# Graph network layers with relational messages, routed experts and tree weights

A Trainium2 kernel in raw Bass, and a series of changes to it. Each change is traced through the code, then its result is given.

In the relational stage the sync engine loads the relation weights in turn into the two buffers `RW[:, b]`, PE multiplies the transposed features by them into PSUM banks `3 * b` to `3 * b + 2`, and the scalar and vector engines copy the result into `XW[:, b]`. The sync engine stores each `XW[:, b]` to `relation_table`, and the Pool engine then gathers one table row per edge into `RING`, from which the scalar engine fills `MSG`. PE sums the messages per destination tile with one-hot matrices that the vector engine builds in `OHG`. The stage runs for two layers of four passes over two buffers, ordered by explicit counting semaphores: `rw_in{b}`, `rel_mm{b}`, `xw_copied{b}` and `xw_stored{b}`. Expert and tree layers later stream their weights through rotating buffers under the same kind of counts.

## The inputs

The reference program's inputs, by name, type and shape:

~~~text
x: float32 [625, 256]
src: int32 [10000]
dst: int32 [10000]
edge_attr_64: float32 [10000, 64]
edge_type_8: int32 [10000]
edge_weight: float32 [10000]
L0_gnn_W1: float32 [8, 256, 256]
L0_gnn_self_w1: float32 [256, 256]
L0_gnn_b1: float32 [256]
L0_gnn_W2: float32 [8, 256, 256]
L0_gnn_self_w2: float32 [256, 256]
L0_gnn_b2: float32 [256]
L0_ffn_Wg: float32 [256, 8]
L0_ffn_bg: float32 [8]
L0_ffn_W1: float32 [8, 256, 512]
L0_ffn_b1: float32 [8, 512]
L0_ffn_W2: float32 [8, 512, 256]
L0_ffn_b2: float32 [8, 256]
L1_gnn_weight: float32 [4, 256, 256]
L1_gnn_bias: float32 [256]
L1_ffn_W_fx: float32 [256, 512]
L1_ffn_b_fx: float32 [512]
L1_ffn_W_x: float32 [256, 512]
L1_ffn_b_x: float32 [512]
L1_ffn_W_slice: float32 [64, 64]
L1_ffn_b_slice: float32 [64]
L1_ffn_W_q: float32 [64, 64]
L1_ffn_W_k: float32 [64, 64]
L1_ffn_W_v: float32 [64, 64]
L1_ffn_W_out: float32 [512, 256]
L1_ffn_b_out: float32 [256]
L1_ffn_temperature: float32 [1, 8, 1, 1]
L2_gnn_W: float32 [256, 256]
L2_gnn_b: float32 [256]
L2_ffn_gate_w: float32 [256, 16]
L2_ffn_gate_b: float32 [16]
L2_ffn_w1: float32 [16, 256, 512]
L2_ffn_b1: float32 [16, 512]
L2_ffn_w2: float32 [16, 512, 256]
L2_ffn_b2: float32 [16, 256]
L2_ffn_gamma: float32 [256]
L2_ffn_beta: float32 [256]
L3_gnn_weight: float32 [320, 256]
L3_gnn_bias: float32 [256]
L3_ffn_w1s: float32 [255, 256]
L3_ffn_b1s: float32 [255]
L3_ffn_w2s: float32 [255, 256, 256]
L3_ffn_b2s: float32 [255, 256]
~~~

## The kernel

This version passes the check below. Parts that the changes do not touch are left out, as marked.

~~~python
from contextlib import ExitStack
import concourse.bass as bass
from concourse import mybir
F32 = mybir.dt.float32
BF16 = mybir.dt.bfloat16
F16 = mybir.dt.float16
I32 = mybir.dt.int32
U32 = mybir.dt.uint32
ALU = mybir.AluOpType
ACT = mybir.ActivationFunctionType
AX = mybir.AxisListType
N = 625
D = 256
P = 125
NT = N // P
KD = D // 128
E = 10000
CH = E // P
PAIRS = CH // 2
R = 8
FE = 64
HD = 64
HP = 4
HID = 512
MH = HID // 128
E0, E2 = 8, 16
NODES = 255
DEPTH = 8
SLOTS = 8
EPS = 1e-5
HALF = (313, 312)
def build(nc, a, out, stop=99):
    v, pe, act, pool, sp = nc.vector, nc.tensor, nc.scalar, nc.gpsimd, nc.sync
    table = nc.dram_tensor("relation_table", (R * N, D), F32).ap()
    with ExitStack() as ctx:
        def sb(name, shape, dt=F32):
            return ctx.enter_context(nc.sbuf_tensor(name, shape, dt))
        sems = {}
        def sem(name):
            if name not in sems:
                sems[name] = ctx.enter_context(nc.semaphore(name))
            return sems[name]
        PS = ctx.enter_context(nc.psum_tensor("PS", [128, 8, 512], F32))
        X = sb("X", [P, NT, D])
        XN = sb("XN", [P, NT, D])
        XT = sb("XT", [128, KD, N])
        XNk = XN[:].rearrange("p t (f k) -> p t k f", k=KD)
        C = sb("C", [P, NT, N])
        CW = sb("CW", [P, NT, N])
        CT = sb("CT", [P, NT, N])
        AET = sb("AET", [FE, N])
# ... lines 52 to 56 left out
        EF = sb("EF", [P, 4, CH])
        GI = sb("GI", [P, CH], I32)
# ... lines 59 to 99 left out
        M = sb("M", [P, NT, E2])
        MT = sb("MT", [E2, N])
        ARENA = 25000
# ... lines 103 to 117 left out
        MSG = view(0, [P, CH, D])
        RING = view(20480, [P, 2, SLOTS, D])
        EA = view(0, [P, CH, FE])
        AE = view(5120, [P, NT, FE])
# ... lines 122 to 124 left out
        TH = view(6700, [1, 3, NT, PAIRS])
# ... lines 126 to 133 left out
        OHS = view(9800, [P, 2, 626], BF16)
        OHB = view(10500, [P, 2, 4, 126], BF16)
        OHF = view(11100, [P, 2, P])
        iot = view(12000, [P, N], I32)
        RW = view(13000, [128, 2, KD, D])
        XW = view(14100, [P, 2, NT, D])
        OHG = view(24576, [P, 2, P])
        W1 = view(0, [128, 2, KD, HID])
        W2 = view(2048, [128, 2, MH, D])
        HT = view(4096, [128, 2, MH, N])
        Y = view(0, [P, 4, NT, D])
        U = view(5120, [P, NT, D])
        S1 = view(6400, [P, NT, D])
        S2 = view(7680, [P, NT, D])
        XMT = view(0, [128, HP, N])
        FX = view(2500, [P, NT, 512])
        SW = view(5060, [P, NT, 512])
        SWT = view(7620, [128, HP, N])
        OXT = view(10120, [128, HP, N])
# ... lines 153 to 156 left out
        STT = view(13252, [128, HP, 128])
        QT = view(13764, [128, HP, 128])
        KT = view(14276, [128, HP, 128])
        VV = view(14788, [128, HP, 128])
        AT = view(15300, [128, HP, HD])
        am = view(15560, [128, 3, HP])
        ABD = view(15600, [128, HP, 128])
        ATT = view(16112, [128, HP, 128])
        OS = view(16624, [128, HP, 128])
# ... lines 166 to 170 left out
        SCO = view(1792, [P, NT, D])
        TM = view(3072, [P, NT, D])
        CO = view(4352, [P, NT, D])
        COT = view(5632, [128, 2, N])
        TU = 5
        TW = view(6900, [128, TU, KD, D])
        WEIGHTS_IN = 16 * (16 + 4 + 8 + 8)
        block = ctx.enter_context(nc.Block())
        def bank_pair(w):
            return [(w, 0, HALF[0]), (w + 1, HALF[0], N)]
        def yslot(t, base):
            return PS[0:P, base + t // 2, (t % 2) * D:(t % 2) * D + D]
        @block.sync
        def _(_sp):
            def bc(x, n=P):
                return x.partition_broadcast(n)
            def feat(w):
                return w.rearrange("(p k) n -> p k n", k=KD)
            for i, n in enumerate(("src", "dst", "edge_type_8")):
                sp.dma_start(ei[:, i, :], a[n].rearrange("(c p) -> c p", p=P)).then_inc(sem("edges_in"), 16)
            sp.dma_start(ef[:, 3, :], a["edge_weight"].rearrange("(c p) -> c p", p=P)).then_inc(sem("edges_in"), 16)
            sp.dma_start(X[:], a["x"].rearrange("(t p) d -> p t d", p=P)).then_inc(sem("x_in"), 16)
            sp.dma_start(EA, a["edge_attr_64"].rearrange("(c p) f -> p c f", p=P)).then_inc(sem("attr_in"), 16)
            sp.dma_start(b1r[0:32, 0, :], a["L0_ffn_b1"].rearrange("e (m p) -> (e m) p", p=128)).then_inc(sem("prep_in"), 16)
            sp.dma_start(b1r[0:64, 1, :], a["L2_ffn_b1"].rearrange("e (m p) -> (e m) p", p=128)).then_inc(sem("prep_in"), 16)
            sp.dma_start(bxr, a["L1_ffn_b_x"].rearrange("(m p) -> m p", p=128)).then_inc(sem("prep_in"), 16)
            sp.dma_start(w2r, a["L2_gnn_W"].rearrange("(o p) f -> p o f", p=128)).then_inc(sem("prep_in"), 16)
            loads = [
                (selfw[:, 0], feat(a["L0_gnn_self_w1"])), (selfw[:, 1], feat(a["L0_gnn_self_w2"])),
                (wg0[:], feat(a["L0_ffn_Wg"])), (wg2[:], feat(a["L2_ffn_gate_w"])),
                (wfx[:], feat(a["L1_ffn_W_fx"])), (wx[:], feat(a["L1_ffn_W_x"])),
                (wout[:], a["L1_ffn_W_out"].rearrange("(m p) n -> p m n", p=128)),
                (l3w[:], feat(a["L3_gnn_weight"][0:D, :])), (l3we[:], a["L3_gnn_weight"][D:D + FE, :]),
                (b2x0[:], a["L0_ffn_b2"]), (b2x2[:], a["L2_ffn_b2"]),
                (bfx[:], bc(a["L1_ffn_b_fx"])), (bsl[:], bc(a["L1_ffn_b_slice"])),
                (temp[:], bc(a["L1_ffn_temperature"].rearrange("a h b c -> (a h b c)"))),
                (bg0[:], bc(a["L0_ffn_bg"])), (bg2[:], bc(a["L2_ffn_gate_b"])),
            ]
            loads += [(cheb[:, k], feat(a["L1_gnn_weight"][k])) for k in range(4)]
            loads += [(bias[:, i, :], bc(a[n])) for i, n in enumerate(
                ("L0_gnn_b1", "L0_gnn_b2", "L1_gnn_bias", "L1_ffn_b_out", "L2_gnn_b",
                 "L2_ffn_gamma", "L2_ffn_beta", "L3_gnn_bias"))]
            for dst, src in loads:
                sp.dma_start(dst, src).then_inc(sem("weights_in"), 16)
            sp.wait_ge(sem("bd_zeroed"), 1)
            for i, n in enumerate(("L1_ffn_W_slice", "L1_ffn_W_q", "L1_ffn_W_k", "L1_ffn_W_v")):
                for h in range(2):
                    sp.dma_start(bd[h * HD:h * HD + HD, i, h * HD:h * HD + HD], a[n]).then_inc(sem("weights_in"), 16)
            assert 16 * (len(loads) + 8) == WEIGHTS_IN
            if stop > 0:
                for layer, n in enumerate(("L0_gnn_W1", "L0_gnn_W2")):
                    wv = a[n].rearrange("r (p k) n -> r p k n", k=KD)
                    tv = table.rearrange("(r t p) d -> r p t d", t=NT, p=P)
                    if layer:
                        sp.wait_ge(sem("msg_copied"), CH)
                        sp.wait_ge(sem("seg0_tile"), NT)
                    for b in range(2):
                        sp.dma_start(RW[:, b], wv[b]).then_inc(sem(f"rw_in{b}"), 16)
                    def store(i, b):
                        sp.wait_ge(sem(f"xw_copied{b}"), i * 2 + (layer * R + 2))
                        sp.dma_start(tv[bass.ds(i * 2 + b, 1)].rearrange("r p t d -> p (r t) d"),
                                     XW[:, b]).then_inc(sem(f"xw_stored{b}"), 16)
                    with sp.Fori(0, R // 2 - 1) as i:
                        for b in range(2):
                            store(i, b)
                            sp.dma_start(RW[:, b].rearrange("p (r k) n -> p r k n", r=1),
                                         wv[bass.ds(i * 2 + (b + 2), 1)].rearrange("r p k n -> p r k n")).then_inc(sem(f"rw_in{b}"), 16)
                    for b in range(2):
                        store(R // 2 - 1, b)
            def experts(tag, ne, w1, w2):
                w1v = a[w1].rearrange("e (p k) h -> e p k h", k=KD)
                w2v = a[w2].rearrange("e (m p) n -> e p m n", p=128)
                with sp.Fori(0, ne // 2) as i:
                    for b in range(2):
                        sp.wait_ge(sem(tag + f"w_free{b}"), i + 1)
                        sp.dma_start(W1[:, b].rearrange("p (e k) h -> p e k h", e=1),
                                     w1v[bass.ds(i * 2 + b, 1)].rearrange("e p k h -> p e k h")).then_inc(sem(tag + f"w_in{b}"), 16)
                        sp.dma_start(W2[:, b].rearrange("p (e m) h -> p e m h", e=1),
                                     w2v[bass.ds(i * 2 + b, 1)].rearrange("e p m h -> p e m h")).then_inc(sem(tag + f"w_in{b}"), 16)
            if stop > 1:
                experts("moe0_", E0, "L0_ffn_W1", "L0_ffn_W2")
            if stop > 5:
                experts("moe2_", E2, "L2_ffn_w1", "L2_ffn_w2")
            if stop > 7:
                sp.wait_ge(sem("arena_free_for_tree"), 1)
                sp.dma_start(w1r[:, 0, :], a["L3_ffn_w1s"][0:128, :]).then_inc(sem("tree_in"), 16)
                sp.dma_start(w1r[0:127, 1, :], a["L3_ffn_w1s"][128:255, :]).then_inc(sem("tree_in"), 16)
                sp.dma_start(b2s[:, 0, :], a["L3_ffn_b2s"][0:128, :]).then_inc(sem("tree_in"), 16)
                sp.dma_start(b2s[0:127, 1, :], a["L3_ffn_b2s"][128:255, :]).then_inc(sem("tree_in"), 16)
                sp.dma_start(b1s[:, 0:NODES], bc(a["L3_ffn_b1s"])).then_inc(sem("tree_in"), 16)
                tw = a["L3_ffn_w2s"].rearrange("j (p k) n -> j p k n", k=KD)
                with sp.Fori(0, NODES // TU) as i:
                    for u in range(TU):
                        sp.wait_ge(sem(f"tree_w_free{u}"), i + 1)
                        sp.dma_start(TW[:, u].rearrange("p (j k) n -> p j k n", j=1),
                                     tw[bass.ds(i * TU + u, 1)].rearrange("j p k n -> p j k n")).then_inc(sem(f"tree_w_in{u}"), 16)
            sp.wait_ge(sem("x_final"), 1)
            sp.dma_start(out.rearrange("(t p) d -> p t d", p=P), X[:]).then_inc(sem("out_stored"), 16)
            sp.wait_ge(sem("out_stored"), 16)
        @block.gpsimd
        def _(_p):
            pool.memset(ident[:], 0.0)
            pool.memset(ones[:], 1.0)
            pool.memset(zeros[:], 0.0)
            pool.memset(bd[:], 0.0)
            pool.drain().then_inc(sem("bd_zeroed"), 1)
            pool.affine_select(out=ident[:], in_=ident[:], compare_op=ALU.not_equal, fill=1.0, base=0,
                               pattern=[[-1, 128]], channel_multiplier=1)
            pool.iota(iot, pattern=[[1, N]], base=0, channel_multiplier=0)
            pool.iota(TH[:, 0].bitcast(I32), pattern=[[P, NT], [0, PAIRS]], base=0, channel_multiplier=0)
            pool.iota(TH[:, 1].bitcast(I32), pattern=[[P, NT], [0, PAIRS]], base=P, channel_multiplier=0)
            pool.iota(TH[:, 2].bitcast(I32), pattern=[[0, NT], [1, PAIRS]], base=0, channel_multiplier=0)
            pool.drain().then_inc(sem("consts"), 1)
            if stop > 0:
                pool.wait_ge(sem("edge_fields"), 1)
                for layer in range(2):
                    for b in range(2):
                        pool.wait_ge(sem(f"xw_stored{b}"), 16 * (R // 2) * (layer + 1))
                    groups = CH // (2 * SLOTS)
                    with pool.Fori(0, groups) as g:
                        for h in range(2):
                            pool.wait_ge(sem(f"slots_free{h}"), g * SLOTS + (layer * groups + 1) * SLOTS)
                            pool.tensor_copy(gis[:, h, :], GI[:, bass.ds(g * (2 * SLOTS) + h * SLOTS, SLOTS)]).then_inc(sem("idx_staged"), 1)
                            pool.wait_ge(sem("idx_staged"), g * 2 + (layer * groups * 2 + h + 1))
                            pool.sem_inc(sem("idx_seen"), 1)
                            for s in range(SLOTS):
                                pool.indirect_dma_start(
                                    out=RING[:, h, s, :], out_offset=None, in_=table,
                                    in_offset=bass.IndirectOffsetOnAxis(ap=gis[:, h, s:s + 1], axis=0),
                                ).then_inc(sem(f"gathered{h}_{s}"), 16)
        @block.scalar
        def _(_a):
            def stats(li):
                act.wait_ge(sem("var_ready"), li + 1)
                act.activation(std5[:], var5[:], ACT.Sqrt).then_inc(sem("std_ready"), 1)
            def features(fi):
                act.wait_ge(sem("xt_mm"), 3 * fi + 1)
                act.copy(XT[:, 0, 0:500], PS[:, 0, 0:500]).then_inc(sem("xt_ready"), 1)
            def edges():
                for t in range(NT):
                    act.wait_ge(sem("edge_tile_mm"), t + 1)
                    for w, dst in ((0, C), (2, CW)):
                        for b, c0, c1 in bank_pair(w):
                            act.copy(dst[:, t, c0:c1], PS[0:P, b, 0:c1 - c0])
                    act.copy(AE[:, t, :], PS[0:P, 4, 0:FE]).then_inc(sem("edge_tile_copied"), 1)
                for i in range(NT):
                    act.wait_ge(sem("ct_mm"), i + 1)
                    act.copy(CT[:, i, 0:500], PS[0:P, (i % 2) * 2, 0:500])
                    act.copy(CT[:, i, 500:N], PS[0:P, (i % 2) * 2 + 1, 0:P]).then_inc(sem("ct_copied"), 1)
                act.wait_ge(sem("aet_mm"), 1)
                act.copy(AET[:, 0:500], PS[0:FE, 4, 0:500])
                act.copy(AET[:, 500:N], PS[0:FE, 5, 0:P]).then_inc(sem("aet_copied"), 1)
                act.wait_ge(sem("degrees"), 1)
                act.activation(sc5[:, 1:4, :], sc5[:, 1:4, :], ACT.Sqrt).then_inc(sem("degree_roots"), 1)
            def relational(layer):
                with act.Fori(0, R // 2) as i:
                    for b in range(2):
                        act.wait_ge(sem(f"rel_mm{b}"), i + (layer * (R // 2) + 1))
                        act.wait_ge(sem(f"xw_stored{b}"), i * 16 + layer * (R // 2) * 16)
                        act.copy(XW[:, b, 0:2, :], PS[0:P, 3 * b, :].rearrange("p (t d) -> p t d", t=2))
                        act.copy(XW[:, b, 2:4, :], PS[0:P, 3 * b + 1, :].rearrange("p (t d) -> p t d", t=2)).then_inc(sem(f"xw_copied{b}"), 1)
                if layer == 0:
                    act.wait_ge(sem("edge_tile_mm"), NT)
                else:
                    act.wait_ge(sem("seg0_tile"), NT)
                groups = CH // (2 * SLOTS)
                with act.Fori(0, groups) as g:
                    for h in range(2):
                        for s in range(SLOTS):
                            act.wait_ge(sem(f"gathered{h}_{s}"), g * 16 + (layer * groups + 1) * 16)
                            act.copy(MSG[:, bass.ds(g * (2 * SLOTS) + (h * SLOTS + s), 1), :], RING[:, h, s:s + 1, :]).then_inc(sem("msg_copied"), 1)
                        act.drain().then_inc(sem(f"slots_free{h}"), SLOTS)
            def experts(tag, ne, func, b1off):
                with act.Fori(0, ne // 2) as i:
                    for b in range(2):
                        act.wait_ge(sem(tag + f"w_free{b}"), i + 1)
                        for m in range(MH):
                            for hf, (bank, c0, c1) in enumerate(bank_pair((m % 2) * 2)):
                                act.wait_ge(sem(tag + "hidden_mm"), i * (4 * MH) + (b * 2 * MH + 2 * m + hf + 1))
                                act.sem_inc(sem(tag + "hidden_seen"), 1)
                                act.activation(HT[:, b, m, c0:c1], PS[:, bank, 0:c1 - c0], func,
                                               bias=b1T[:, bass.ds(i * (2 * MH) + (b1off + b * MH + m), 1)]).then_inc(sem(tag + "hidden"), 1)
            if stop > 0:
                for h in range(2):
                    act.sem_inc(sem(f"slots_free{h}"), SLOTS)
            edges()
            if stop > 0:
                stats(0)
                features(0)
                relational(0)
                features(1)
                relational(1)
            if stop > 1:
                stats(1)
                features(2)
                experts("moe0_", E0, ACT.Gelu, 0)
            if stop > 2:
                stats(2)
                features(3)
            if stop > 3:
                stats(3)
                features(4)
# ... lines 373 to 398 left out
        def _(_t):
            def rows(j=0):
                return slice(j * P, j * P + P)
            def features(fi):
                for k in range(KD):
                    for t in range(NT - 1):
                        if k == 0:
                            pe.wait_ge(sem("xn_ready"), NT * fi + t + 1)
                        last = pe.transpose(PS[:, k, rows(t)], XNk[:, t, k, :], ident[0:P, 0:P])
                    last.then_inc(sem("xt_mm"), 1)
                pe.wait_ge(sem("xn_ready"), NT * fi + NT)
                for k in range(KD):
                    last = pe.transpose(PS[:, 2, rows(k)], XNk[:, NT - 1, k, :], ident[0:P, 0:P])
                last.then_inc(sem("xt_mm"), 1)
                pe.wait_ge(sem("xt_ready"), 3 * fi + 3)
            def rowprod(dst, w, t, n=None, start=True, stop_=True):
                for k in range(KD):
                    last = pe.matmul(dst, XT[:, k, rows(t)], w[:, k, :] if n is None else w[:, k, n],
                                     start=start and k == 0, stop=stop_ and k == KD - 1, skip_group_check=True)
                return last
            def edges():
# ... lines 420 to 438 left out
                for b in range(2):
                    pe.sem_inc(sem(f"oh_free{b}"), PAIRS + 1)
                for t in range(NT):
                    lo = pe.value_load(rng[0:1, 0, t:t + 1], min_val=0, max_val=PAIRS - 1)
                    hi = pe.value_load(rng[0:1, 1, t:t + 1], min_val=1, max_val=PAIRS)
                    step = pe.value_load(rng[0:1, 2, t:t + 1], min_val=0, max_val=PAIRS * (NT + 1) + 1)
                    if t:
                        pe.wait_ge(sem("edge_tile_copied"), t)
                    for w in (0, 2):
                        for bank, c0, c1 in bank_pair(w):
                            pe.matmul(PS[0:P, bank, 0:c1 - c0], zeros[0:P, 0:P], zeros[0:P, 0:c1 - c0],
                                      start=True, stop=False, skip_group_check=True)
                    pe.matmul(PS[0:P, 4, 0:FE], zeros[0:P, 0:P], zeros[0:P, 0:FE], start=True, stop=False, skip_group_check=True)
                    with pe.Fori(lo, hi) as j:
                        for b in range(2):
                            pe.wait_ge(sem(f"oh_ready{b}"), j + step)
                            for i in range(4):
                                for bank, c0, c1 in bank_pair(0 if i == 0 else 2):
                                    pe.matmul(PS[0:P, bank, 0:c1 - c0], OHB[:, b, i, 0:P], OHS[:, b, c0:c1],
                                              start=False, stop=False, skip_group_check=True)
                            pe.matmul(PS[0:P, 4, 0:FE], OHF[:, b, :], EA[:, bass.ds(j * 2 + b, 1), :],
                                      start=False, stop=False, skip_group_check=True).then_inc(sem(f"oh_free{b}"), 1)
                    for w in (0, 2):
                        for bank, c0, c1 in bank_pair(w):
                            pe.matmul(PS[0:P, bank, 0:c1 - c0], zeros[0:P, 0:P], zeros[0:P, 0:c1 - c0],
                                      start=False, stop=True, skip_group_check=True)
                    pe.matmul(PS[0:P, 4, 0:FE], zeros[0:P, 0:P], zeros[0:P, 0:FE], start=False, stop=True,
                              skip_group_check=True).then_inc(sem("edge_tile_mm"), 1)
                pe.wait_ge(sem("edge_tile_copied"), NT)
                for i in range(NT):
                    if i >= 2:
                        pe.wait_ge(sem("ct_copied"), i - 1)
                    for j in range(NT):
                        last = pe.transpose(PS[0:P, (i % 2) * 2 + j // 4, rows(j % 4)], C[:, j, rows(i)], ident[0:P, 0:P])
                    last.then_inc(sem("ct_mm"), 1)
                for j in range(NT):
                    last = pe.transpose(PS[0:FE, 4 + j // 4, rows(j % 4)], AE[:, j, :], ident[0:P, 0:P])
                last.then_inc(sem("aet_mm"), 1)
                pe.wait_ge(sem("ct_copied"), NT)
                pe.wait_ge(sem("aet_copied"), 1)
            def relational(layer):
                with pe.Fori(0, R // 2) as i:
                    for b in range(2):
                        pe.wait_ge(sem(f"rw_in{b}"), i * 16 + (layer * (R // 2) + 1) * 16)
                        pe.wait_ge(sem(f"xw_copied{b}"), i * 2 + layer * R)
                        for t in range(NT):
                            last = rowprod(yslot(t, 3 * b), RW[:, b], t)
                        last.then_inc(sem(f"rel_mm{b}"), 1)
                for b in range(2):
                    pe.wait_ge(sem(f"xw_copied{b}"), R * (layer + 1))
                for b in range(2):
                    pe.sem_inc(sem(f"seg{layer}_free{b}"), PAIRS + 1)
                for t in range(NT):
                    lo = pe.value_load(rng[0:1, 0, t:t + 1], min_val=0, max_val=PAIRS - 1)
                    hi = pe.value_load(rng[0:1, 1, t:t + 1], min_val=1, max_val=PAIRS)
                    step = pe.value_load(rng[0:1, 2, t:t + 1], min_val=0, max_val=PAIRS * (NT + 1) + 1)
                    acc = PS[0:P, t, 0:D]
                    rowprod(acc, selfw[:, layer], t, stop_=False)
                    with pe.Fori(lo, hi) as j:
                        for b in range(2):
                            pe.wait_ge(sem(f"seg{layer}_ready{b}"), j + step)
                            pe.wait_ge(sem("msg_copied"), j * 2 + (layer * CH + b + 1))
                            pe.matmul(acc, OHG[:, b, :], MSG[:, bass.ds(j * 2 + b, 1), :],
                                      start=False, stop=False, skip_group_check=True).then_inc(sem(f"seg{layer}_free{b}"), 1)
                    pe.matmul(acc, zeros[0:P, 0:P], zeros[0:P, 0:D], start=False, stop=True,
                              skip_group_check=True).then_inc(sem(f"seg{layer}_tile"), 1)
            def experts(tag, ne, wg, b2x):
                for t in range(NT):
                    last = rowprod(PS[0:P, 7, t * ne:t * ne + ne], wg, t)
                last.then_inc(sem(tag + "route_mm"), 1)
                pe.wait_ge(sem(tag + "route"), 1)
                for t in range(NT):
                    last = pe.transpose(PS[0:ne, 5 + t // 4, rows(t % 4)], M[:, t, 0:ne], ident[0:P, 0:P])
                last.then_inc(sem(tag + "route_mm"), 1)
                pe.wait_ge(sem(tag + "route"), 2)
                for t in range(NT):
                    last = pe.matmul(yslot(t, 4), MT[0:ne, rows(t)], b2x[:], start=True, stop=True)
                last.then_inc(sem(tag + "route_mm"), 1)
                for b in range(2):
                    pe.sem_inc(sem(tag + f"w_free{b}"), 1)
                with pe.Fori(0, ne // 2) as i:
                    for b in range(2):
                        pe.wait_ge(sem(tag + f"w_in{b}"), i * 32 + 32)
                        for m in range(MH):
                            for hf, (bank, c0, c1) in enumerate(bank_pair((m % 2) * 2)):
                                n = b * 2 * MH + 2 * m + hf - 3
                                if n >= 1:
                                    pe.wait_ge(sem(tag + "hidden"), i * (4 * MH) + n)
                                for k in range(KD):
                                    last = pe.matmul(PS[:, bank, 0:c1 - c0], W1[:, b, k, m * 128:m * 128 + 128], XT[:, k, c0:c1],
                                                     start=(k == 0), stop=(k == KD - 1))
                                last.then_inc(sem(tag + "hidden_mm"), 1)
                        pe.wait_ge(sem(tag + "hidden"), i * (4 * MH) + (b + 1) * 2 * MH)
# ... lines 532 to 539 left out
            def spmm(mat, rhs, i, dst, stop_=True):
                for j in range(NT):
                    last = pe.matmul(dst, mat[:, j, rows(i)], rhs(j), start=(j == 0), stop=stop_ and j == NT - 1,
                                     skip_group_check=True)
                return last
# ... lines 545 to 657 left out
            if stop > 7:
# ... lines 659 to 680 left out
                for s in range(2):
                    pe.sem_inc(sem(f"tree_added{s}"), 3)
                for u in range(TU):
                    pe.sem_inc(sem(f"tree_w_free{u}"), 1)
                with pe.Fori(0, NODES // TU) as i:
                    for u in range(TU):
# ... lines 687 to 695 left out
        def _(_v):
# ... lines 697 to 711 left out
            def features(fi):
                v.wait_ge(sem("xt_mm"), 3 * fi + 2)
                v.tensor_copy(XT[:, 1, 0:500], PS[:, 1, 0:500]).then_inc(sem("xt_ready"), 1)
                v.wait_ge(sem("xt_mm"), 3 * fi + 3)
                v.tensor_copy(XT[:, :, 500:N], PS[:, 2, 0:2 * P].rearrange("p (k n) -> p k n", k=2)).then_inc(sem("xt_ready"), 1)
            def load_range(t):
                return (v.value_load(rng[0:1, 0, t:t + 1], min_val=0, max_val=PAIRS - 1),
                        v.value_load(rng[0:1, 1, t:t + 1], min_val=1, max_val=PAIRS),
                        v.value_load(rng[0:1, 2, t:t + 1], min_val=0, max_val=PAIRS * (NT + 1) + 1))
            def edges():
# ... lines 722 to 754 left out
                def over_tiles(x):
                    return x.unsqueeze(1).to_broadcast([1, NT, PAIRS])
# ... lines 757 to 788 left out
                v.tensor_copy(w2T[:], PS[:, 3, :].rearrange("p (k o) -> p k o", k=KD))
                v.drain().then_inc(sem("prep_out"), 1)
                for b in range(2):
                    v.sem_inc(sem(f"oh_ready{b}"), PAIRS)
                for t in range(NT):
                    lo, hi, step = load_range(t)
                    own = io16[:, t * P:t * P + P]
                    with v.Fori(lo, hi) as j:
                        for b in range(2):
                            v.wait_ge(sem(f"oh_free{b}"), j + step)
                            col = bass.ds(j * 2 + b, 1)
                            v.tensor_scalar(OHS[:, b, 0:N], io16[:], EF[:, 0, col], None, ALU.is_equal)
                            v.tensor_scalar(OHB[:, b, 0, 0:P], own, EF[:, 1, col], None, ALU.is_equal)
                            for i in range(3):
                                v.tensor_scalar(OHB[:, b, i + 1, 0:P], own, EF[:, 1, col], WP3[:, i, col], ALU.is_equal, ALU.mult)
                            v.tensor_scalar(OHF[:, b, :], own, EF[:, 1, col], None, ALU.is_equal).then_inc(sem(f"oh_ready{b}"), 1)
                v.wait_ge(sem("edge_tile_copied"), NT)
                v.tensor_reduce(sc5[:, 0, :], C[:], AX.X, ALU.add)
                for t in range(NT):
                    v.tensor_tensor(OHF[:, 0, :], C[:, t, t * P:t * P + P], ident[0:P, 0:P], ALU.mult)
                    v.drain()
                    v.tensor_reduce(dg5[:, t:t + 1], OHF[:, 0, :], AX.X, ALU.add)
                    v.drain()
                v.wait_ge(sem("ct_copied"), NT)
                v.tensor_reduce(dis[:], CT[:], AX.X, ALU.add)
                v.drain()
                v.tensor_scalar(sc5[:, 1, :], dis[:], 1.0, None, ALU.add)
                v.tensor_scalar(sc5[:, 2, :], dis[:], 1.0, None, ALU.max)
                v.tensor_scalar(sc5[:, 3, :], sc5[:, 0, :], 1.0, None, ALU.max)
                v.drain().then_inc(sem("degrees"), 1)
                v.wait_ge(sem("degree_roots"), 1)
                v.reciprocal(dis[:], sc5[:, 1, :])
                v.reciprocal(nout[:], sc5[:, 2, :])
                v.reciprocal(nin[:], sc5[:, 3, :])
                v.drain()
                v.tensor_tensor(q5[:], dis[:], dis[:], ALU.mult)
                v.drain()
                v.scalar_tensor_tensor(out=q5[:], in0=dg5[:], scalar=1.0, in1=q5[:], op0=ALU.add, op1=ALU.subtract)
                v.drain()
            def relational(layer):
                with v.Fori(0, R // 2) as i:
                    for b in range(2):
                        v.wait_ge(sem(f"rel_mm{b}"), i + (layer * (R // 2) + 1))
                        v.wait_ge(sem(f"xw_stored{b}"), i * 16 + layer * (R // 2) * 16)
                        v.tensor_copy(XW[:, b, 4, :], PS[0:P, 3 * b + 2, 0:D]).then_inc(sem(f"xw_copied{b}"), 1)
                for b in range(2):
                    v.sem_inc(sem(f"seg{layer}_ready{b}"), PAIRS)
                def finish(t):
                    v.wait_ge(sem(f"seg{layer}_tile"), t + 1)
                    if layer == 0:
                        v.tensor_tensor(XN[:, t, :], PS[0:P, t, 0:D], bias[:, 0, :], ALU.add)
                        v.drain()
                        v.tensor_scalar(XN[:, t, :], XN[:, t, :], 0.0, None, ALU.max).then_inc(sem("xn_ready"), 1)
                    else:
                        v.tensor_tensor(XN[:, t, :], PS[0:P, t, 0:D], bias[:, 1, :], ALU.add)
                        v.drain()
                        v.tensor_tensor(X[:, t, :], X[:, t, :], XN[:, t, :], ALU.add)
                for t in range(NT):
                    lo, hi, step = load_range(t)
                    with v.Fori(lo, hi) as j:
                        for b in range(2):
                            v.wait_ge(sem(f"seg{layer}_free{b}"), j + step)
                            v.tensor_scalar(OHG[:, b, :], io16[:, t * P:t * P + P], EF[:, 1, bass.ds(j * 2 + b, 1)], None,
                                            ALU.is_equal).then_inc(sem(f"seg{layer}_ready{b}"), 1)
                    if t:
                        finish(t - 1)
                finish(NT - 1)
                v.drain()
            def experts(tag, ne, bg, soft, acc):
                v.wait_ge(sem(tag + "route_mm"), 1)
                v.tensor_tensor(gate[:, :, 0:ne], PS[0:P, 7, 0:NT * ne].rearrange("p (t e) -> p t e", e=ne),
                                bg[:].unsqueeze(1).to_broadcast([P, NT, ne]), ALU.add)
                v.drain()
                for t in range(NT):
                    v.max(gmax[:, t, :], gate[:, t, 0:ne])
                v.drain()
                for t in range(NT):
                    v.max_index(gidx[:, t, :], gmax[:, t, :], gate[:, t, 0:ne])
                v.drain()
                v.tensor_copy(gidf[:], gidx[:, :, 0:2])
                if soft:
                    v.tensor_tensor(gwt[:, :, 0], gmax[:, :, 1], gmax[:, :, 0], ALU.subtract).then_inc(sem("top2_diff"), 1)
                    v.wait_ge(sem("top2_exp"), 1)
                    v.tensor_scalar(gwt[:, :, 2], gwt[:, :, 1], 1.0, None, ALU.add)
                    v.drain()
                    v.reciprocal(gwt[:, :, 2], gwt[:, :, 2])
                    v.drain()
# ... lines 876 to 903 left out
            def bank_tiles(base, n=D):
                for g, (t0, t1) in enumerate(((0, 2), (2, 4), (4, 5))):
                    yield t0, t1, PS[0:P, base + g, 0:(t1 - t0) * D].rearrange("p (t d) -> p t d", d=D)[:, :, 0:n]
# ... lines 907 to 1116 left out
_INS = ['x', 'src', 'dst', 'edge_attr_64', 'edge_type_8', 'edge_weight', 'L0_gnn_W1', 'L0_gnn_self_w1', 'L0_gnn_b1',
# ... lines 1118 to 1123 left out
def kernel(**inputs):
# ... lines 1125 to 1130 left out
    for name in _INS:
        x = _np.ascontiguousarray(inputs[name])
        arrays[f"in_{name}"] = x
        args[name] = nc.dram_tensor(f"in_{name}", x.shape, _mybir.dt.from_np(x.dtype), kind="ExternalInput").ap()
    out = nc.dram_tensor("out_x", (N, D), F32, kind="ExternalOutput").ap()
# ... lines 1136 to 1139 left out
~~~

## The check

Each version is built for the chip and then run in the instruction-level simulator with its race detector on. The run must end, and the outputs must be finite and agree with the reference within bounds. A version can fail by a data race (a PSUM bank conflict among them), a semaphore race, a deadlock, NaN or inf, wrong values, a read of memory that it has not written, or a refusal by the build. The simulator fills memory that was never written with NaN and refuses most reads of bytes that still belong to an earlier tile.

## Change 1, to the kernel above

~~~diff
--- before.py
+++ after.py
@@ -218,6 +218,9 @@
                     sp.dma_start(bd[h * HD:h * HD + HD, i, h * HD:h * HD + HD], a[n]).then_inc(sem("weights_in"), 16)
             assert 16 * (len(loads) + 8) == WEIGHTS_IN
             if stop > 0:
+                for b in range(2):
+                    sp.sem_inc(sem(f"xw_stored{b}"), 16)
+                    sp.sem_inc(sem(f"xw_copied{b}"), 1)
                 for layer, n in enumerate(("L0_gnn_W1", "L0_gnn_W2")):
                     wv = a[n].rearrange("r (p k) n -> r p k n", k=KD)
                     tv = table.rearrange("(r t p) d -> r p t d", t=NT, p=P)
@@ -227,7 +230,7 @@
                     for b in range(2):
                         sp.dma_start(RW[:, b], wv[b]).then_inc(sem(f"rw_in{b}"), 16)
                     def store(i, b):
-                        sp.wait_ge(sem(f"xw_copied{b}"), i * 2 + (layer * R + 2))
+                        sp.wait_ge(sem(f"xw_copied{b}"), i * 2 + (layer * R + 3))
                         sp.dma_start(tv[bass.ds(i * 2 + b, 1)].rearrange("r p t d -> p (r t) d"),
                                      XW[:, b]).then_inc(sem(f"xw_stored{b}"), 16)
                     with sp.Fori(0, R // 2 - 1) as i:
@@ -285,7 +288,7 @@
                 pool.wait_ge(sem("edge_fields"), 1)
                 for layer in range(2):
                     for b in range(2):
-                        pool.wait_ge(sem(f"xw_stored{b}"), 16 * (R // 2) * (layer + 1))
+                        pool.wait_ge(sem(f"xw_stored{b}"), 16 * (R // 2) * (layer + 1) + 16)
                     groups = CH // (2 * SLOTS)
                     with pool.Fori(0, groups) as g:
                         for h in range(2):
@@ -326,7 +329,7 @@
                 with act.Fori(0, R // 2) as i:
                     for b in range(2):
                         act.wait_ge(sem(f"rel_mm{b}"), i + (layer * (R // 2) + 1))
-                        act.wait_ge(sem(f"xw_stored{b}"), i * 16 + layer * (R // 2) * 16)
+                        act.wait_ge(sem(f"xw_stored{b}"), i * 16 + (layer * (R // 2) + 1) * 16)
                         act.copy(XW[:, b, 0:2, :], PS[0:P, 3 * b, :].rearrange("p (t d) -> p t d", t=2))
                         act.copy(XW[:, b, 2:4, :], PS[0:P, 3 * b + 1, :].rearrange("p (t d) -> p t d", t=2)).then_inc(sem(f"xw_copied{b}"), 1)
                 if layer == 0:
@@ -480,12 +483,12 @@
                 with pe.Fori(0, R // 2) as i:
                     for b in range(2):
                         pe.wait_ge(sem(f"rw_in{b}"), i * 16 + (layer * (R // 2) + 1) * 16)
-                        pe.wait_ge(sem(f"xw_copied{b}"), i * 2 + layer * R)
+                        pe.wait_ge(sem(f"xw_copied{b}"), i * 2 + (layer * R + 1))
                         for t in range(NT):
                             last = rowprod(yslot(t, 3 * b), RW[:, b], t)
                         last.then_inc(sem(f"rel_mm{b}"), 1)
                 for b in range(2):
-                    pe.wait_ge(sem(f"xw_copied{b}"), R * (layer + 1))
+                    pe.wait_ge(sem(f"xw_copied{b}"), R * (layer + 1) + 1)
                 for b in range(2):
                     pe.sem_inc(sem(f"seg{layer}_free{b}"), PAIRS + 1)
                 for t in range(NT):
@@ -829,7 +832,7 @@
                 with v.Fori(0, R // 2) as i:
                     for b in range(2):
                         v.wait_ge(sem(f"rel_mm{b}"), i + (layer * (R // 2) + 1))
-                        v.wait_ge(sem(f"xw_stored{b}"), i * 16 + layer * (R // 2) * 16)
+                        v.wait_ge(sem(f"xw_stored{b}"), i * 16 + (layer * (R // 2) + 1) * 16)
                         v.tensor_copy(XW[:, b, 4, :], PS[0:P, 3 * b + 2, 0:D]).then_inc(sem(f"xw_copied{b}"), 1)
                 for b in range(2):
                     v.sem_inc(sem(f"seg{layer}_ready{b}"), PAIRS)
~~~

The sync engine adds 16 to each `xw_stored{b}` and 1 to each `xw_copied{b}` at the start, and the printed waits on both semaphores rise by the same amounts. Two things are to be checked: whether `store` still passes only after both copies into `XW[:, b]`, and whether the added increments are ordered safely against the DMA and engine increments of the same semaphores.

Each pass of `relational` adds two to `xw_copied{b}`: one on the scalar copy into `XW[:, b, 2:4, :]` and one on the vector copy into `XW[:, b, 4, :]`. With the added 1, pass `i` ends at `2 * i + 8 * layer + 3`, the threshold in `store`. PE starts pass `i` only at `i * 2 + (layer * R + 1)`, so neither copier can run a pass ahead and lend its increment. `store` passes only after both copies.

In the first pass both copiers wait for `rel_mm{b}`, which PE signals after `xw_copied{b}` >= 1, so only `sp.sem_inc` can supply that 1. A store is issued only after `xw_copied{b}` reaches 3, so the first 16 of `xw_stored{b}` is likewise the added one. Each later store waits for copies that themselves waited for the store before it, so one DMA per semaphore is in flight.

The closing counts agree: PE asks for 9 and 17, the Pool engine for 80 and 144. Every wait has one meaning and can be met.

Verdict: it passes the check.

Result: the version passed the check.

## Change 2, on top of change 1

~~~diff
--- before.py
+++ after.py
@@ -218,9 +218,6 @@
                     sp.dma_start(bd[h * HD:h * HD + HD, i, h * HD:h * HD + HD], a[n]).then_inc(sem("weights_in"), 16)
             assert 16 * (len(loads) + 8) == WEIGHTS_IN
             if stop > 0:
-                for b in range(2):
-                    sp.sem_inc(sem(f"xw_stored{b}"), 16)
-                    sp.sem_inc(sem(f"xw_copied{b}"), 1)
                 for layer, n in enumerate(("L0_gnn_W1", "L0_gnn_W2")):
                     wv = a[n].rearrange("r (p k) n -> r p k n", k=KD)
                     tv = table.rearrange("(r t p) d -> r p t d", t=NT, p=P)
@@ -488,7 +485,7 @@
                             last = rowprod(yslot(t, 3 * b), RW[:, b], t)
                         last.then_inc(sem(f"rel_mm{b}"), 1)
                 for b in range(2):
-                    pe.wait_ge(sem(f"xw_copied{b}"), R * (layer + 1) + 1)
+                    pe.wait_ge(sem(f"xw_copied{b}"), R * (layer + 1))
                 for b in range(2):
                     pe.sem_inc(sem(f"seg{layer}_free{b}"), PAIRS + 1)
                 for t in range(NT):
@@ -832,7 +829,7 @@
                 with v.Fori(0, R // 2) as i:
                     for b in range(2):
                         v.wait_ge(sem(f"rel_mm{b}"), i + (layer * (R // 2) + 1))
-                        v.wait_ge(sem(f"xw_stored{b}"), i * 16 + (layer * (R // 2) + 1) * 16)
+                        v.wait_ge(sem(f"xw_stored{b}"), i * 16 + layer * (R // 2) * 16)
                         v.tensor_copy(XW[:, b, 4, :], PS[0:P, 3 * b + 2, 0:D]).then_inc(sem(f"xw_copied{b}"), 1)
                 for b in range(2):
                     v.sem_inc(sem(f"seg{layer}_ready{b}"), PAIRS)
~~~

The opening increments of `xw_stored{b}` and `xw_copied{b}` are removed, and PE's closing wait and the vector wait in `relational` return to lower thresholds. Two things are to be checked: whether PE's first wait on `xw_copied{b}` in `relational` can be met by increments that do not depend on it, and whether the scalar engine's first wait on `xw_stored{b}` can be met likewise.

PE's first pass waits for `rw_in0` >= 16, which the opening load of `RW[:, 0]` supplies. It then waits at `pe.wait_ge(sem(f"xw_copied{b}"), i * 2 + (layer * R + 1))`, which asks for 1. `xw_copied0` starts at 0. Its two increments sit on `act.copy` and `v.tensor_copy`, and both engines first wait for `rel_mm0` >= 1. That count comes from `last.then_inc(sem(f"rel_mm{b}"), 1)`, which lies behind PE's wait. PE needs a copy, and the copy needs PE: the circle is closed with both counts at 0.

The scalar engine's next line asks for `xw_stored0` >= 16. Only `store` adds to that semaphore, and it waits for `xw_copied0` >= 3, while one pass supplies 2. This is a second impossible wait, but the scalar engine stands one line earlier, on `rel_mm0`, so PE's wait is the one that blocks first.

The sync engine stays in `store(0, 0)`, and the Pool engine waits for an `xw_stored0` of 80. The kernel deadlocks in the first relational pass.

Verdict: it deadlocks.

Result: the version deadlocked.

~~~text
DeadlockException: Deadlock detected!
simulate(): machine quiescent with 40 timeline(s) still parked — deadlock:
  Core 0: PE waits for ACT, ACT waits for PE.
  The program has branches, so an instruction said to be still to come may never run.
  Core 0: PE is stuck at I-1774 (Matmult, kernel.py:416): xw_copied0 (Sem108) is 0 and must be >= 1. ACT I-563 (TensorCopy, kernel.py
~~~

## Change 3, on top of change 1

~~~diff
--- before.py
+++ after.py
@@ -329,7 +329,7 @@
                 with act.Fori(0, R // 2) as i:
                     for b in range(2):
                         act.wait_ge(sem(f"rel_mm{b}"), i + (layer * (R // 2) + 1))
-                        act.wait_ge(sem(f"xw_stored{b}"), i * 16 + (layer * (R // 2) + 1) * 16)
+                        act.wait_ge(sem(f"xw_stored{b}"), i * 16 + layer * (R // 2) * 16)
                         act.copy(XW[:, b, 0:2, :], PS[0:P, 3 * b, :].rearrange("p (t d) -> p t d", t=2))
                         act.copy(XW[:, b, 2:4, :], PS[0:P, 3 * b + 1, :].rearrange("p (t d) -> p t d", t=2)).then_inc(sem(f"xw_copied{b}"), 1)
                 if layer == 0:
~~~

The scalar engine's wait on `xw_stored{b}` in `relational` is lowered by 16, while the opening increment stays. Two things are to be checked: whether the store of the previous contents of `XW[:, b]` has landed before `act.copy` overwrites slots 0 to 3, and whether the first pass of layer 1 starts only after layer 0's last stores from `XW`.

Pass `i` of layer 0 now asks for `i * 16`, and the added 16 stands in for one store, so this line no longer covers `store(i - 1, b)`. `act.copy` also waits for `rel_mm{b}`, which PE signals after `rw_in{b}` >= `(i + 1) * 16`. The load completing that count is issued on the sync queue directly after `store(i - 1, b)`.

The store moves 125 partitions and uses 5 SDMA engines; the load moves 128 and uses 16. The Trainium skill, "DMA: Bandwidth & Descriptors", states that HWDGE takes the lowest-numbered engines and that an engine's semaphore increment lands after all its earlier writes. The load's full 16 therefore proves that the store has landed before slots 0 to 3 are overwritten.

Layer 1's first pass asks for 64, the added 16 plus three stores. Its first `RW` load, however, follows `msg_copied` >= 80. Those copies need gathers that the Pool engine issues after `xw_stored{b}` >= 80 for both `b`: the added 16 plus four stores. The last stores precede the pass, and layer 1's passes 1 to 3 repeat layer 0's argument with 64 added to both counts.

Verdict: it passes the check.

Result: the version passed the check.

## Change 4, to the kernel above

~~~diff
--- before.py
+++ after.py
@@ -326,7 +326,7 @@
                 with act.Fori(0, R // 2) as i:
                     for b in range(2):
                         act.wait_ge(sem(f"rel_mm{b}"), i + (layer * (R // 2) + 1))
-                        act.wait_ge(sem(f"xw_stored{b}"), i * 16 + layer * (R // 2) * 16)
+                        act.wait_ge(sem(f"xw_stored{b}"), i * 16 + (layer * (R // 2) + 1) * 16)
                         act.copy(XW[:, b, 0:2, :], PS[0:P, 3 * b, :].rearrange("p (t d) -> p t d", t=2))
                         act.copy(XW[:, b, 2:4, :], PS[0:P, 3 * b + 1, :].rearrange("p (t d) -> p t d", t=2)).then_inc(sem(f"xw_copied{b}"), 1)
                 if layer == 0:
~~~

The scalar engine's wait on `xw_stored{b}` in `relational` is raised by 16, with no other count altered. Two things are to be checked: whether `xw_stored{b}` can reach the first threshold before the scalar copies that `store` awaits through `xw_copied{b}`, and whether the last threshold of each layer is reachable from the stores issued by then.

In the first pass PE finds `rw_in0` at 16 and `xw_copied0` >= 0, and raises `rel_mm0` to 1. The vector engine waits for `xw_stored0` >= 0, copies slot 4 and brings `xw_copied0` to 1. The scalar engine now waits for `xw_stored0` >= 16 before its copies. Only `store` adds to that semaphore, and `store(0, 0)` waits for `xw_copied0` >= 2. The missing increment is on the second `act.copy`, behind the scalar engine's wait. With `xw_stored0` at 0 and `xw_copied0` at 1, the sync and scalar engines wait for each other.

The last threshold of layer 0 is 64, four stores, yet the fourth store waits for the scalar copy of that same pass. Layer 1 ends at 128, with the eighth store placed likewise. Every pass asks for a store that depends on it.

The rest follow: PE needs `rw_in0` >= 32, whose load comes after `store(0, 0)`; the vector engine needs `rel_mm0` >= 2; the Pool engine needs `xw_stored0` >= 64. Nothing can move.

Verdict: it deadlocks.

Result: the version deadlocked.

~~~text
DeadlockException: Deadlock detected!
simulate(): machine quiescent with 7 timeline(s) still parked — deadlock:
  Core 0: SP waits for ACT, ACT waits for SP.
  The program has branches, so an instruction said to be still to come may never run.
  Core 0: SP is stuck at I-5879 (FusedRegOps, just before kernel.py:231): xw_copied0 (Sem108) is 1 and must be >= 2. ACT I-563 (TensorCopy, kernel.py:331) would add 1, but comes 1 instruction after I-562, where ACT is stuck; 3 more instructions would add to it.
  Core 0: ACT is stuck at I-562 (TensorCopy, kernel.py:330): xw_stored0 (Sem109) is 0 and must be >= 16. SP I-115 (DMACopy, kernel.py:231) would add 16, but comes 1 instruction after I-5879, where SP is stuck; 3 more instructions would add to it.
[cut]
~~~

## Change 5, on top of change 1

~~~diff
--- before.py
+++ after.py
@@ -483,7 +483,7 @@
                 with pe.Fori(0, R // 2) as i:
                     for b in range(2):
                         pe.wait_ge(sem(f"rw_in{b}"), i * 16 + (layer * (R // 2) + 1) * 16)
-                        pe.wait_ge(sem(f"xw_copied{b}"), i * 2 + (layer * R + 1))
+                        pe.wait_ge(sem(f"xw_copied{b}"), i * 2 + layer * R)
                         for t in range(NT):
                             last = rowprod(yslot(t, 3 * b), RW[:, b], t)
                         last.then_inc(sem(f"rel_mm{b}"), 1)
~~~

PE's wait on `xw_copied{b}` before the `rowprod` calls in `relational` is lowered by one, while the opening increment stays. Two things are to be checked: whether both the scalar and vector copies out of banks `3 * b` to `3 * b + 2` are complete before PE rewrites them, and whether the wait on `rw_in{b}` orders PE behind `store`'s wait on `xw_copied{b}`.

In layer 0 PE now asks for `2 * i` before pass `i`. The added 1 and the `2 * (i - 1)` copies of older passes make `2 * i - 1`, so one copy of pass `i - 1` satisfies this line, and the other may still be reading its bank. Pass 0 of layer 0 has no earlier relational copy. Pass 0 of layer 1 asks for 8, but PE has already passed its closing wait for 9, the added 1 plus all eight copies. For passes 1 to 3, another line has to order the rewrite.

That line is the one just above: `rw_in{b}` must reach `(i + 1) * 16`. The load completing that count is issued by the sync engine after `store(i - 1, b)`, whose wait asks for `2 * i + 1`, the added 1 plus both copies of every earlier pass. The sync engine takes that wait before it issues either DMA, so no completion order between the DMAs is needed.

Layer 1 adds 8 to each copy count. When PE reaches its `xw_copied{b}` wait, both copies are already counted, so the banks are free and it does not matter which copier came first.

Verdict: it passes the check.

Result: the version passed the check.

## Change 6, on top of change 1

~~~diff
--- before.py
+++ after.py
@@ -832,7 +832,7 @@
                 with v.Fori(0, R // 2) as i:
                     for b in range(2):
                         v.wait_ge(sem(f"rel_mm{b}"), i + (layer * (R // 2) + 1))
-                        v.wait_ge(sem(f"xw_stored{b}"), i * 16 + (layer * (R // 2) + 1) * 16)
+                        v.wait_ge(sem(f"xw_stored{b}"), i * 16 + layer * (R // 2) * 16)
                         v.tensor_copy(XW[:, b, 4, :], PS[0:P, 3 * b + 2, 0:D]).then_inc(sem(f"xw_copied{b}"), 1)
                 for b in range(2):
                     v.sem_inc(sem(f"seg{layer}_ready{b}"), PAIRS)
~~~

The vector engine's wait on `xw_stored{b}` in `relational` is lowered by 16, while the opening increment stays. Two things are to be checked: whether the wait on `rel_mm{b}` comes only after layer 0's last stores when layer 1 begins, and whether the previous store from `XW[:, b]` has finished before `v.tensor_copy` overwrites `XW[:, b, 4, :]`.

In layer 1's first pass the vector engine waits for `rel_mm{b}` >= 5 and `xw_stored{b}` >= 64, where 64 is the added 16 plus three stores. PE's fifth increment of `rel_mm{b}` follows `rw_in{b}` >= 80, the fifth load. The sync engine issues that load after `msg_copied` reaches `CH`, 80. Each of those copies waits for a gather, and the Pool engine starts gathering after `xw_stored{b}` >= 80 for both `b`: the added 16 plus four stores. Layer 0's last stores have landed before `rel_mm{b}` reaches 5.

Inside a layer, pass `i` can meet its lowered count without `store(i - 1, b)`. The `rel_mm{b}` wait still stands behind the `RW` load that the sync queue issues after that store. The store's 125 partitions give 5 SDMA engines and the load's 128 give 16, which include those 5. The Trainium skill, "DMA: Bandwidth & Descriptors", says that an engine's semaphore increment lands after its earlier writes. The load's full 16 thus shows that the store is finished before `v.tensor_copy` writes `XW[:, b, 4, :]`.

Verdict: it passes the check.

Result: the version passed the check.
